# A change to a kernel

A Trainium2 kernel in raw Bass. Each change is traced through the code before it is run; then its result is given, and at the end why.

## The inputs

From the reference program:

~~~python
kernel_name = 'mk_gnn_resnorm_d4_gnn_r16_5ee241'
~~~

The reference program's inputs, by name, type and shape:

~~~text
x: float32 [6250, 16]
src: int32 [200000]
dst: int32 [200000]
edge_attr_16: float32 [200000, 16]
edge_attr_8: float32 [200000, 8]
edge_type_8: int32 [200000]
node_vec1: float32 [6250, 1]
L0_gnn_W_msg: float32 [16, 256]
L0_gnn_b_msg: float32 [256]
L0_gnn_W_attn: float32 [16, 256]
L0_gnn_b_attn: float32 [256]
L1_gnn_W1: float32 [8, 16, 16]
L1_gnn_root1: float32 [16, 16]
L1_gnn_b1: float32 [16]
L1_gnn_W2: float32 [8, 16, 16]
L1_gnn_root2: float32 [16, 16]
L1_gnn_b2: float32 [16]
L2_gnn_W_msg_tp: float32 [16, 8, 16]
L2_gnn_W_msg_lin: float32 [16, 16]
L2_gnn_W_upd_tp: float32 [16, 16, 16]
L2_gnn_W_upd_lin: float32 [16, 16]
L3_gnn_edge_w: float32 [3, 8, 256]
L3_gnn_edge_b: float32 [3, 256]
L3_gnn_root_w: float32 [3, 16, 16]
L3_gnn_root_b: float32 [3, 16]
L3_gnn_bn_gamma: float32 [2, 16]
L3_gnn_bn_beta: float32 [2, 16]
L3_gnn_pred_w: float32 [16, 16]
L3_gnn_pred_b: float32 [16]
~~~

## The kernel

This version passes the check below. Parts that the changes do not touch are left out, as marked.

~~~python
from contextlib import ExitStack
import concourse.bass as bass
from concourse import mybir
F32 = mybir.dt.float32
I32 = mybir.dt.int32
I16 = mybir.dt.int16
BF16 = mybir.dt.bfloat16
F32R = mybir.dt.float32r
ALU = mybir.AluOpType
ACT = mybir.ActivationFunctionType
X = mybir.AxisListType.X
N, D = 6250, 16
EDGES, E = 200000, 200704
NP, NJ, JT = 6272, 56, 49
CH, T = 128, 1568
C2 = D * D
U0 = 4
LASTS = 49
TB0, NB0 = 8, 196
TB, NB = 28, 56
BIG = 1e30
# ... lines 22 to 29 stand in the diff
class Signal:
    def __init__(self, sem):
        self.sem, self.given, self.taken = sem, 0, 0
    def up(self, n=1):
        self.given += n
        return self.sem, n
    def now(self):
        return self.sem, self.given
    def next(self, n=1):
        self.taken += n
        return self.sem, self.taken
class Since:
    def __init__(self, sem):
        self.sem, self.base = sem, 0
    def at(self, n):
        return self.sem, n + self.base
class Blk:
# ... lines 47 to 52 left out
    def exists(self):
        return not isinstance(self.i, int) or 0 <= self.u * self.i + self.k < self.n
    def on(self, d):
        return Blk(self.i, self.k + d, self.n, self.tb, self.u)
    def count(self, per, more):
        return self.i * (self.u * per) + (self.k * per + more)
    def slot(self, per, more):
        return self.i * per + more
    def cols(self):
        return bass.ds(self.i * (self.u * self.tb) + self.k * self.tb, self.tb)
def due(count):
    return not isinstance(count, int) or count > 0
def loop(eng, body, n, tb, first=None, last=None, u=2, tail=1):
    if first:
        first(Blk(0, 0, n, tb, u))
    for k in range(u):
        body(Blk(0, k, n, tb, u))
    with eng.Fori(1, n // u - tail) as i:
        for k in range(u):
            body(Blk(i, k, n, tb, u))
    for i in range(n // u - tail, n // u):
        for k in range(u):
            body(Blk(i, k, n, tb, u))
    if last:
        last(Blk(n // u - 1, u - 1, n, tb, u))
def bc(ap, n, at):
    x = ap.unsqueeze(at)
    shape = list(x.shape)
    shape[at] = n
    return x.to_broadcast(shape)
def flat(ap):
    return ap.rearrange("p j f -> p (j f)")
def program(nc, io, out):
    ctx = ExitStack()
    with ctx:
        def sem(name):
            return ctx.enter_context(nc.semaphore(name))
        def signal(name):
            return Signal(sem(name))
        def sb(name, shape, dt=F32, c=ctx):
            return c.enter_context(nc.sbuf_tensor(name, shape, dt))
        def dram(name, shape, dt=F32):
            return nc.dram_tensor(name, shape, dt, kind="Internal").ap()
        V, S, PE, PO, SP = nc.vector, nc.scalar, nc.tensor, nc.gpsimd, nc.sync
# ... lines 97 to 99 left out
        pick_a = dram("pick_a", (T, 128), I16)
        pick_b = dram("pick_b", (T, 128), I16)
# ... lines 102 to 107 left out
        keep = sb("keep", [CH, T + 1])
# ... lines 109 to 113 left out
        before = sb("chain_mask", [CH, CH])
# ... lines 115 to 129 left out
        PS = ctx.enter_context(nc.psum_tensor("PS", [128, 8, 512], F32))
        xT_ps = PS[:, 0:2, :].rearrange("p b c -> p (b c)")[:, 0:896]
        prod_ps = PS[:, 2:4, :].rearrange("p b c -> p (b c)")[:, 0:896]
        vd, pd = signal("vector_done"), signal("pool_done")
# ... lines 134 to 203 left out
        def setup_pool():
# ... lines 205 to 216 left out
            PO.affine_select(out=ident[:, :], in_=ident[:, :], compare_op=ALU.not_equal, fill=1.0,
                             base=0, pattern=[[-1, 128]], channel_multiplier=1).then_inc(*consts.up())
            PO.affine_select(out=down[0][:, :], in_=down[0][:, :], compare_op=ALU.not_equal, fill=1.0,
                             base=-1, pattern=[[1, 128]], channel_multiplier=-1).then_inc(*consts.up())
            PO.affine_select(out=down[1][:, :], in_=down[1][:, :], compare_op=ALU.not_equal, fill=1.0,
                             base=127, pattern=[[128, 128]], channel_multiplier=-1).then_inc(*consts.up())
            PO.affine_select(out=valid[:, :], in_=valid[:, :], compare_op=ALU.is_ge, fill=0.0,
                             base=N - 1, pattern=[[-128, NJ]], channel_multiplier=-1).then_inc(*consts.up())
            PO.affine_select(out=group_mask[:, :], in_=group_mask[:, :], compare_op=ALU.is_ge, fill=0.0,
                             base=0, pattern=[[-16, 8]], channel_multiplier=1).then_inc(*pd.up())
            PO.wait_ge(*pd.now())
            PO.affine_select(out=group_mask[:, :], in_=group_mask[:, :], compare_op=ALU.is_ge, fill=0.0,
                             base=15, pattern=[[16, 8]], channel_multiplier=-1).then_inc(*consts.up())
# ... lines 230 to 377 left out
        L = ExitStack()
        def pair(name):
            return [sem(f"{name}{k}") for k in TWO]
# ... lines 381 to 412 left out
        def l0_sync():
# ... lines 414 to 427 left out
            def store_sums(b):
# ... lines 429 to 436 left out
            def first(b):
# ... lines 438 to 440 left out
            def body(b):
# ... lines 442 to 463 left out
        def l0_tensor():
            def weigh(b, n, message):
# ... lines 466 to 469 left out
                for r in TWO:
                    row = 32 * (2 * (n % 2) + r)
                    mm = PE.matmul(PS[0:CH, 4 * message + 2 * (n % 2) + r, 0:C2], efT[b.k][row:row + D + 1, n // 2, :],
# ... lines 473 to 648 left out
        def chain_tensor():
            for k in TWO:
                for c in range(3):
                    of = last_s[:, c - 1, 128 * k:128 * k + 128] if c else last_m[:, 128 * k:128 * k + 128]
# ... lines 653 to 719 left out
        L = ExitStack()
        rb = [sb(f"rb{k}", [128, 7, 2 * C2], F32, L) for k in range(7)]
# ... lines 722 to 792 left out
        def times_tensor():
            PE.wait_ge(*bd_up.next())
            PE.wait_ge(*xT_up.next())
            for k in range(7):
                mm = PE.matmul(PS[:, 2 + k // 4, 128 * (k % 4):128 * (k % 4) + 128],
# ... lines 798 to 816 left out
        norm = sb("norm", [CH, T])
        L2 = ExitStack()
        L = ExitStack()
# ... lines 820 to 828 left out
        more = sb("more", [CH, 2, 8], F32, L)
# ... lines 830 to 845 left out
        def coef_pool():
            PO.wait_ge(*lg_clear.next(2))
            PO.affine_select(out=lt[:, :], in_=lt[:, :], compare_op=ALU.is_gt, fill=0.0,
                             base=0, pattern=[[1, CH]], channel_multiplier=-1).then_inc(*lg_up.up())
            PO.affine_select(out=gt[:, :], in_=gt[:, :], compare_op=ALU.is_gt, fill=0.0,
                             base=0, pattern=[[-1, CH]], channel_multiplier=1).then_inc(*lg_up.up())
# ... lines 852 to 860 left out
        def coef_vector():
            V.memset(lt[:, :], 1.0).then_inc(*lg_clear.up())
            V.memset(gt[:, :], 1.0).then_inc(*lg_clear.up())
            V.memset(norm[:, :], 0.0).then_inc(*vd.up())
            for k, of in enumerate((first_of, last_of)):
                V.tensor_scalar(dg[k][:, :], ident[0:CH, 0:CH], of[:, 0:1], None, ALU.mult).then_inc(*v2t.up())
            V.tensor_scalar(isf[:, :], dstf[:, :], first_of[:, 0:1], None, ALU.is_equal).then_inc(*vd.up())
            V.tensor_scalar(isl[:, :], dstf[:, :], last_of[:, 0:1], None, ALU.is_equal).then_inc(*vd.up())
# ... lines 869 to 879 left out
            for k, (row, of) in enumerate(((fr, last_of), (fr, first_of), (lr, last_of), (lr, first_of))):
                V.tensor_scalar(q_[k][:, :], row[:, :], of[:, 0:1], None, ALU.is_equal).then_inc(*vd.up())
# ... lines 882 to 886 left out
            for r in range(8):
                cr = coef_sb[:, :, r]
                V.wait_ge(*vd.now())
                V.tensor_scalar(cnt[:, :], ty[:, :], float(r), None, ALU.is_equal).then_inc(*vd.up())
                V.wait_ge(*vd.now())
                V.tensor_tensor_scan(cnt[:, :], keep[:, 0:T], cnt[:, :], 0.0, ALU.mult, ALU.add).then_inc(*vd.up())
# ... lines 893 to 899 left out
            V.nop().then_inc(*v2t.up())
            V.wait_ge(*t2v.next(2))
            V.tensor_copy(more[:, :, :], PS[0:CH, 2:4, 0:8]).then_inc(*vd.up())
            for r in range(8):
# ... lines 904 to 911 left out
                V.scalar_tensor_tensor(out=cnt[:, :], in0=ty[:, :], scalar=float(r), in1=cr,
                                       op0=ALU.is_equal, op1=ALU.mult).then_inc(*vd.up())
                V.wait_ge(*vd.now())
                V.tensor_tensor(norm[:, :], norm[:, :], cnt[:, :], ALU.add).then_inc(*vd.up())
            V.wait_ge(*vd.now())
            V.tensor_scalar(norm[:, :], norm[:, :], 1.0, None, ALU.max).then_inc(*vd.up())
            V.wait_ge(*vd.now())
            V.reciprocal(norm[:, :], norm[:, :]).then_inc(*vd.up())
            V.wait_ge(*vd.now())
            for r in range(8):
                V.scalar_tensor_tensor(out=coef_sb[:, :, r], in0=ty[:, :], scalar=float(r), in1=norm[:, :],
                                       op0=ALU.is_equal, op1=ALU.mult).then_inc(*co_up.up())
# ... lines 924 to 932 left out
        parts = sb("parts", [128, 2, KT, A9 * D], F32R)
        pick = sb("pick", [128, KT], F32)
        pick_row = sb("pick_row", [128, 1], F32)
# ... lines 936 to 941 left out
        iota_up, before_ps, patch_in, patch_up, patch_out = (signal("iota"), signal("sums_before"), signal("patches_got"),
                                                             signal("patches"), signal("patches_put"))
        def conv_constants_pool():
            PO.iota(pick[:, :], pattern=[[128, KT]], base=0, channel_multiplier=1,
                    allow_small_or_imprecise_dtypes=True).then_inc(*iota_up.up())
            PO.iota(gi[:, :], pattern=[[1, 8]], base=0, channel_multiplier=0,
                    allow_small_or_imprecise_dtypes=True).then_inc(*iota_up.up())
        def conv_constants_vector():
# ... lines 950 to 952 left out
            V.tensor_reduce(pick_row[:, :], gi[:, :], X, ALU.add).then_inc(*vd.up())
        conv_constants_pool()
        conv_constants_vector()
        def split_vector(x):
            big_ = tn[:, 0:JT, :].rearrange("p (a c) f -> p c a f", c=KT)
            src_ = x[:, 0:JT, :].rearrange("p (a c) f -> p c a f", c=KT)
# ... lines 959 to 965 left out
            for c in range(KT):
                V.tensor_copy(parts[:, 0, c, :].rearrange("p (a f) -> p a f", a=A9), big_[:, c, :, :]).then_inc(*vd.up())
                V.tensor_tensor(parts[:, 1, c, :].rearrange("p (a f) -> p a f", a=A9), src_[:, c, :, :],
                                big_[:, c, :, :], ALU.subtract).then_inc(*vd.up())
            V.wait_ge(*vd.now())
        def expand_sync(R, table, rows, weights, always):
# ... lines 972 to 975 left out
            for k in range(7):
                n = min(JT - 8 * k, 8)
                SP.wait_ge(*tab_up.next())
                SP.nop(nofuse=True)
# ... lines 980 to 982 left out
        def expand_vector(R, wide, rows):
            V.wait_ge(*every_up.next(16 * 8 * (R - 7)))
            for q in range(8):
                V.tensor_scalar(wide[:, q, :], every[:, 0:R, :].rearrange("p r o -> p (r o)"),
                                group_mask[:, q:q + 1], None, ALU.mult).then_inc(*wide_up.up())
            turn_vector()
            for k in range(7):
                at = 4 * (k % 2)
                V.wait_ge(*tab_ps.next())
                V.tensor_copy(rows[:, 8 * k:8 * k + 8, :].rearrange("p (q s) n -> p q (s n)", s=2),
                              PS[:, at:at + 4, 0:2 * R * D]).then_inc(*tab_up.up())
        def expand_tensor(R, x, wide):
# ... lines 995 to 997 left out
            for k in range(7):
# ... lines 999 to 1001 left out
                for q in range(4):
                    mm = PE.matmul(PS[:, at + q, 0:2 * R * D], xT[:, 128 * k:128 * k + 128],
                                   wide[:, 2 * q:2 * q + 2, :].rearrange("p s n -> p (s n)"))
                mm.then_inc(*tab_ps.up())
        def expand_nodes(name, x, weights, always=None, split=True):
            R = 9 if always is not None else 8
            table = table9 if always is not None else table8
            L = ExitStack()
            wide = sb(f"{name}wide", [128, 8, R * D], F32, L)
            rows = sb(f"{name}rows", [128, NJ, R * D], F32, L)
            expand_vector(R, wide, rows)
            expand_sync(R, table, rows, weights, always)
            expand_tensor(R, x, wide)
            if split:
                split_vector(x)
            nc.all_engine_barrier()
            L.close()
# ... lines 1019 to 1289 stand in the diff
                PO.wait_ge(*patch_up.next())
                PO.nop(nofuse=True)
                PO.indirect_dma_start(sums, bass.IndirectOffsetOnAxis(ap=patch_sum[:, 0:1], axis=0),
                                      patch_g[:, 0:D], None, bounds_check=lim_s, oob_is_err=False)\
                    .then_inc(*patch_out.up(16))
                PO.wait_ge(*patch_out.now())
                PO.nop(nofuse=True)
                for j in range(JT):
                    PO.indirect_dma_start(agg[:, j, :], None, sums,
                                          bass.IndirectOffsetOnAxis(ap=end_idx[:, j:j + 1], axis=0)).then_inc(s_agg, 16)
            def patch_vector():
                V.wait_ge(*patch_in.next(16))
                V.wait_ge(*before_ps.next())
                V.tensor_tensor(patch_g[:, 0:D], patch_g[:, 0:D], PS[0:CH, 0, 0:D], ALU.add).then_inc(*patch_up.up())
                V.wait_ge(*patch_up.now())
            patch_tensor()
            patch_pool()
# ... lines 1307 to 1309 left out
        def conv_by_source():
            L = ExitStack()
            G = TB // 4
            ix = [sb(f"mix{k}", [CH, TB], I32, L) for k in TWO]
            yg = [sb(f"myg{k}", [CH, TB, 8 * D], F32, L) for k in TWO]
            co = [sb(f"mco{k}", [CH, TB, 8], F32, L) for k in TWO]
            msg = [sb(f"mmsg{k}", [CH, TB, D], F32, L) for k in TWO]
# ... lines 1317 to 1321 left out
            hot = [sb(f"hot{k}", [CH, A7], BF16, L) for k in range(8)]
            io8 = sb("io8", [CH, 8], F32, L)
            mkb = sb("mkb", [CH, TB, 8], BF16, L)
            iob = sb("iob", [CH, A7], I16, L)
# ... lines 1326 to 1328 left out
            m_ix, m_g, m_co = pair("m_ix"), pair("m_g"), pair("m_co")
# ... lines 1330 to 1334 left out
            def first_pool():
                PO.iota(io8[:, :], pattern=[[1, 8]], base=0, channel_multiplier=0,
                        allow_small_or_imprecise_dtypes=True).then_inc(*m_iota.up())
                PO.iota(iob[:, :], pattern=[[1, A7]], base=0, channel_multiplier=0,
# ... lines 1339 to 1346 left out
            def m_sync():
                def load_ix(b):
                    if due(n := b.slot(16 * TB, 0)):
                        SP.wait_ge(m_g[b.k], n)
                        SP.nop(nofuse=True)
                    SP.dma_start(ix[b.k][:, :], dst_cols[:, b.cols()]).then_inc(m_ix[b.k], 16)
                    if due(n := b.on(-2).count(2, 1)):
                        SP.wait_ge(c_rd, n)
                        SP.nop(nofuse=True)
                    SP.dma_start(co[b.k][:, :, :], ea8_c[:, b.cols(), :]).then_inc(m_co[b.k], 16)
                def body(b):
                    if b.on(1).exists():
                        load_ix(b.on(1))
                loop(SP, body, NB, TB, first=load_ix)
            def m_pool():
                def gather(b):
                    PO.wait_ge(m_ix[b.k], b.slot(16, 16))
                    if due(n := b.on(-1).count(2, 0)):
                        PO.wait_ge(c_rd, n)
                    PO.nop(nofuse=True)
# ... lines 1367 to 1371 left out
            def m_tensor():
                def spread(b, q):
                    PE.wait_ge(c_lhs, b.count(3 * G, 3 * q + 3))
                    for r in range(4):
                        PE.wait_ge(c_hot, b.count(TB, 4 * q + r + 1))
                        for part in range(3):
                            for k in TWO:
                                mm = PE.matmul(PS[:, 6 + k, 0:A7 // 2], lhs[(G * b.k + q) % 2][:, r, part, :],
                                               hot[4 * ((G * b.k + q) % 2) + r][:, k * A7 // 2:(k + 1) * A7 // 2],
                                               start=False, stop=False)
                        mm.then_inc(c_ag, 1)
                def body(b):
# ... lines 1384 to 1393 left out
            def m_scalar():
                def body(b):
                    S.wait_ge(c_mk, b.count(1, 1))
                    if due(n := b.on(-1).count(3 * G, 0)):
                        S.wait_ge(c_lhs, n)
                    S.activation(mkx[b.k][:, :, :, :].rearrange("p t a f -> p (t a) f"),
                                 bc(mkb[:, :, :].rearrange("p t a -> p (t a)"), D, 2), ACT.Copy).then_inc(c_mkx, 1)
                    S.wait_ge(c_rd, b.count(2, 2))
                    if due(n := b.count(4, 0)):
                        S.wait_ge(c_ms, n)
                    S.activation(ms[:, :, :], msg[b.k][:, :, :], ACT.Silu, scale=(D * 8) ** -0.5).then_inc(c_ms, 1)
                    for n in range(3):
                        if n:
                            S.wait_ge(c_m3, b.count(2, n))
                        else:
                            S.wait_ge(c_ms, b.count(4, 1))
                        S.activation(m3[b.k][:, :, n, :], ms[:, :, :], ACT.Copy).then_inc(c_ms, 1)
                loop(S, body, NB, TB)
            def m_vector():
# ... lines 1413 to 1417 left out
                def scale_rows(b):
                    V.wait_ge(m_co[b.k], b.slot(16, 16))
                    V.wait_ge(m_g[b.k], b.slot(16 * TB, 16 * TB))
                    prods = yg[b.k][:, :, :].rearrange("p t (r o) -> p t r o", r=8)
                    V.tensor_tensor(prods, prods, bc(co[b.k][:, :, :], D, 3), ALU.mult).then_inc(c_rd, 1)
                def add_up(b):
                    V.wait_ge(c_rd, b.count(2, 1))
                    if due(n := b.on(-1).count(4, 0)):
                        V.wait_ge(c_ms, n)
                    V.tensor_reduce(msg[b.k][:, :, :], yg[b.k][:, :, :].rearrange("p t (r o) -> p t o r", r=8),
                                    X, ALU.add).then_inc(c_rd, 1)
# ... lines 1429 to 1431 left out
                def scatter_operands(b, q):
# ... lines 1433 to 1438 left out
                    for n in range(3):
                        V.tensor_tensor(lhs[(G * b.k + q) % 2][:, :, n, :].rearrange("p t (a f) -> p t a f", a=8),
                                        mkx[b.k][:, 4 * q:4 * q + 4, :, :],
                                        bc(m3[b.k][:, 4 * q:4 * q + 4, n, :], 8, 2), ALU.mult).then_inc(c_lhs, 1)
                    for r in range(4):
                        if due(m := b.count(TB, 4 * q + r - 7)):
                            V.wait_ge(c_ag, m)
                        V.tensor_scalar(hot[4 * ((G * b.k + q) % 2) + r][:, :], iob[:, :], bst[:, 4 * q + r:4 * q + r + 1], None,
                                        ALU.is_equal).then_inc(c_hot, 1)
                def body(b):
# ... lines 1449 to 1589 left out
        def update_tensor():
            PE.wait_ge(*wu_in.next(16))
            for j in range(0, NJ, 2):
                PE.wait_ge(*v2t.next())
                for k in range(4):
                    mm = PE.transpose(PS[:, 0, 128 * k:128 * k + 128], zu[:, 128 * k:128 * k + 128], ident[:, :])
                mm.then_inc(*t2v.up())
                PE.wait_ge(*v2t.next())
                for k in range(4):
                    mm = PE.matmul(PS[:, 4 + k // 2, (j // 2) * D:(j // 2) * D + D], zuT[:, k, :], wu[:, k % 2, :],
# ... lines 1600 to 1707 left out
def kernel(**inputs):
# ... lines 1709 to 1714 left out
    for name in NAMES:
# ... lines 1716 to 1719 left out
        if name == "edge_attr_16":
            turned = np.zeros((T // 4, 4, 32, CH), arr.dtype)
# ... lines 1722 to 1735 left out
~~~

## The check

Each version is built for the chip and then run in the instruction-level simulator with its race detector on. The run must end, and the outputs must be finite and agree with the reference within bounds. A version can fail by a data race, a semaphore race, a deadlock, NaN or inf, wrong values, a read of memory that it has not written, or a refusal by the build. The simulator fills memory that was never written with NaN and refuses most reads of bytes that still belong to an earlier tile. The race detector takes semaphore waits and drains, with what follows from them, as order. Queue order serves between TensorE's matmuls and transposes, except in the row-tile case below; on another engine it does not order a compute instruction's write after an earlier compute instruction's read, whatever the distance. It also counts as data races, when nothing orders them, two engines on one PSUM bank and 32-partition quadrant, reads included; two matmuls from different row tiles of one tiling mode into one bank and quadrant; and two Pool instructions in which different Q7 cores both read or both write the same 16 partitions, the cores being counted from each operand's start partition. A wait on an engine's compute instruction covers its earlier compute instructions. Most reads of SBUF or PSUM bytes last written under another tensor's name are refused, padding included.

## Change 1, to the kernel above

~~~diff
--- before.py
+++ after.py
@@ -22,8 +22,8 @@
 SKIP = 1 << 20
 A7 = 784
 TBC, NBC = 56, 28
-NG, HG = 36, 5
-HALF = ((0, 3), (3, 5))
+NG, HG = 24, 8
+NPK = TBC - NG
 A9, KT = 7, 7
 EPS = 1e-5
 TWO = range(2)
@@ -1019,271 +1019,358 @@
         c_ix, c_co, c_st = pair("c_ix"), pair("c_co"), pair("c_st")
         h_ra, h_rb = pair("h_ra"), pair("h_rb")
         c_ix, c_co, c_st, h_ra, h_rb = ([Since(x) for x in two_] for two_ in (c_ix, c_co, c_st, h_ra, h_rb))
-        c_sc, c_tr, c_msg, c_run = Since(sem("c_sc")), Since(sem("c_tr")), Since(sem("c_msg")), Since(sem("c_run"))
-        h_oh, h_g, h_mk = Since(sem("h_oh")), Since(sem("h_pg")), Since(sem("h_mk"))
-        h_sel, h_cp = Since(sem("h_sel")), Since(sem("h_cp"))
+        c_sc, c_pr, c_al, c_tr, c_msg = (Since(sem(n)) for n in ("c_sc", "c_pr", "c_al", "c_tr", "c_msg"))
+        c_kp, c_cr, c_run, c_tp = (Since(sem(n)) for n in ("c_kp", "c_cr", "c_run", "c_tp"))
+        h_oh, h_cv, h_g, h_mk, h_sel = (Since(sem(n)) for n in ("h_oh", "h_cv", "h_pg", "h_mk", "h_sel"))
+        c_gs = [[Since(x) for x in pair(n)] for n in ("c_typed_rows", "c_rows")]
         LOOP = dict(n=NBC, tb=TBC)
-        def par(b, q):
-            return (HG * b.k + q) % 2
         def conv(no, name, edge, both=False):
             L = ExitStack()
             R = 9 if both else 8
             Y0 = 0 if both else NG
-            MS, TR = (1, 3) if both else (2, 2)
+            NSC, NTR = (6, 13) if both else (0, 6)
             index_c = src_c if both else typed
             table = table9 if both else table8.rearrange("n (r o) -> (n r) o", o=D)
             ix = [sb(f"{name}ix{k}", [CH, NG], I32, L) for k in TWO]
             co = [sb(f"{name}co{k}", [CH, TBC - Y0, 8], F32, L) for k in TWO]
             yr = None if both else [sb(f"{name}yr{k}", [CH, NG, D], F32, L) for k in TWO]
             yg = [sb(f"{name}yg{k}", [CH, TBC - Y0, R * D], F32, L) for k in TWO]
-            msg = [sb(f"{name}msg{k}", [CH, TBC, D], F32, L) for k in TWO]
-            run = [sb(f"{name}run{k}", [CH, TBC, D], F32, L) for k in TWO]
-            WD = [512 * (z - a) for a, z in HALF]
-            hot_ = [sb(f"{name}hot{k}", [128, KT, WD[k]], F32R, L) for k in TWO]
-            ra = [sb(f"{name}ra{k}", [128, WD[k]], I16, L) for k in TWO]
-            rb2 = [sb(f"{name}rb{k}", [128, WD[k]], I16, L) for k in TWO]
+            run = [sb(f"{name}run{k}", [CH, D, TBC], F32, L) for k in TWO]
+            turned = [sb(f"{name}turned{k}", [CH, TBC, D], F32, L) for k in TWO]
+            kp = [sb(f"{name}kp{k}", [CH, D, TBC], F32, L) for k in TWO]
+            hb = [sb(f"{name}hb{k}", [128, KT, 1024], BF16, L) for k in TWO]
+            hot_ = [sb(f"{name}hot{k}", [128, KT, 512], F32R, L) for k in TWO]
+            ra = [sb(f"{name}ra{k}", [128, 2048], I16, L) for k in TWO]
+            rb2 = [sb(f"{name}rb{k}", [128, 2048], I16, L) for k in TWO]
             mx = [dstf[0:A9 * D, 512 * k:512 * k + 512] for k in TWO]
-            c_g = pair(f"{name}_g")
+            c_g = c_gs[both]
             sums_c = sums[0:E, :].rearrange("(p t) f -> p t f", p=CH)
             def groups(b, more):
                 return b.count(HG, more)
             def some(b, first, n):
                 return bass.ds(b.i * (2 * TBC) + b.k * TBC + first, n)
+            def weighed(q):
+                bank = (6, 0)[q % 2]
+                return PS[:, bank:bank + 2, :].rearrange("p g (t c) -> p (g t) c", c=256)
             def conv_sync():
-                def load_ix(b):
-                    if due(n := b.slot(16 * NG, 0)):
-                        SP.wait_ge(c_g[b.k], n)
-                        SP.nop(nofuse=True)
-                    SP.dma_start(ix[b.k][:, :], index_c[:, some(b, 0, NG)]).then_inc(c_ix[b.k].sem, 16)
-                def load_co(b):
-                    if due(n := b.on(-2).count(1, 1)):
-                        SP.wait_ge(*c_sc.at(n))
-                        SP.nop(nofuse=True)
-                    SP.dma_start(co[b.k][:, :, :], edge[:, some(b, Y0, TBC - Y0), :]).then_inc(c_co[b.k].sem, 16)
                 def rows(b, half, from_):
-                    return from_[some(b, NG + 4 * HALF[half][0], 4 * (HALF[half][1] - HALF[half][0])), :]\
-                        .rearrange("(a t) c -> a (t c)", a=1).to_broadcast([128, WD[half]])
+                    return from_[some(b, NG + 16 * half, 16), :].rearrange("(a t) c -> a (t c)", a=1).to_broadcast([128, 2048])
                 def load_low(b, half):
-                    if due(n := b.on(-1).count(2 * KT, KT + KT * half)):
+                    if due(n := b.on(-1).count(4 * KT, 2 * KT * half + 2 * KT)):
                         SP.wait_ge(*h_oh.at(n))
                         SP.nop(nofuse=True)
                     SP.dma_start(rb2[half][:, :], rows(b, half, pick_b)).then_inc(h_rb[half].sem, 16)
                 def load_high(b, half):
-                    if due(n := groups(b.on(-1), HALF[half][1])):
+                    if due(n := groups(b.on(-1), 4 * half + 4)):
                         SP.wait_ge(*h_mk.at(n))
                         SP.nop(nofuse=True)
                     SP.dma_start(ra[half][:, :], rows(b, half, pick_a)).then_inc(h_ra[half].sem, 16)
+                def load_ix(b):
+                    if due(n := b.slot(16 * NG, 0)):
+                        SP.wait_ge(*c_g[b.k].at(n))
+                        SP.nop(nofuse=True)
+                    SP.dma_start(ix[b.k][:, :], index_c[:, some(b, 0, NG)]).then_inc(c_ix[b.k].sem, 16)
+                def load_co(b):
+                    if due(n := groups(b.on(-2), HG)):
+                        SP.wait_ge(*c_pr.at(n))
+                        SP.nop(nofuse=True)
+                        if both:
+                            SP.wait_ge(*c_sc.at(b.on(-2).count(NSC, NSC)))
+                            SP.nop(nofuse=True)
+                    SP.dma_start(co[b.k][:, :, :], edge[:, some(b, Y0, TBC - Y0), :]).then_inc(c_co[b.k].sem, 16)
                 def store_sums(b):
-                    SP.wait_ge(*c_run.at(b.count(D, D)))
+                    SP.wait_ge(*c_tp.at(b.count(1, 1)))
                     SP.nop(nofuse=True)
-                    SP.dma_start(sums_c[:, b.cols(), :], run[b.k][:, :, :]).then_inc(c_st[b.k].sem, 16)
-                def picks_ahead(nx):
-                    if nx.on(1).exists():
-                        load_low(nx.on(1), 1)
-                def picks_after(nx):
-                    if nx.on(1).exists():
-                        load_high(nx.on(1), 0)
-                    if nx.on(2).exists():
-                        load_low(nx.on(2), 0)
-                    if nx.on(1).exists():
-                        load_high(nx.on(1), 1)
+                    SP.dma_start(sums_c[:, b.cols(), :], turned[b.k][:, :, :]).then_inc(c_st[b.k].sem, 16)
                 def first(b):
-                    load_low(b, 0)
-                    load_low(b, 1)
-                    load_high(b, 0)
-                    load_high(b, 1)
-                    load_ix(b)
-                    load_ix(b.on(1))
-                    load_co(b)
-                    load_co(b.on(1))
-                    load_low(b.on(1), 0)
-                    picks_ahead(b)
-                    picks_after(b)
+                    for half in TWO:
+                        load_low(b, half)
+                        load_high(b, half)
+                    for k in TWO:
+                        load_ix(b.on(k))
+                        load_co(b.on(k))
+                    for half in TWO:
+                        load_low(b.on(1), half)
+                        load_high(b.on(1), half)
                 def body(b):
-                    if b.on(2).exists():
+                    more = b.on(2).exists()
+                    if more:
                         load_ix(b.on(2))
+                        load_low(b.on(2), 0)
                     if b.on(-1).exists():
                         store_sums(b.on(-1))
-                    if b.on(1).exists():
-                        picks_ahead(b.on(1))
-                    if b.on(2).exists():
+                    if more:
                         load_co(b.on(2))
-                    if b.on(1).exists():
-                        picks_after(b.on(1))
-                loop(SP, body, **LOOP, first=first, last=store_sums, tail=2)
+                        load_high(b.on(2), 0)
+                        load_low(b.on(2), 1)
+                        load_high(b.on(2), 1)
+                loop(SP, body, **LOOP, first=first, last=store_sums)
                 for k in TWO:
                     SP.wait_ge(*c_st[k].at(16 * NBC // 2))
             def conv_pool():
                 def gather(b):
                     PO.wait_ge(*c_ix[b.k].at(b.slot(16, 16)))
                     PO.nop(nofuse=True)
-                    if due(n := b.on(-2).count(MS, MS)):
+                    if due(n := b.on(-2).count(2, 2)):
                         PO.wait_ge(*c_msg.at(n))
                         PO.nop(nofuse=True)
                     for q in range(NG):
                         to = yg[b.k][:, q, :] if both else yr[b.k][:, q, :]
                         PO.indirect_dma_start(to, None, table, bass.IndirectOffsetOnAxis(ap=ix[b.k][:, q:q + 1], axis=0))\
-                            .then_inc(c_g[b.k], 16)
+                            .then_inc(c_g[b.k].sem, 16)
                 loop(PO, gather, **LOOP)
             def conv_tensor():
-                def pick_rows(b, n):
-                    q, third = n // 3, n % 3
-                    half = int(q >= HALF[1][0])
-                    if third == 0:
-                        PE.wait_ge(*h_oh.at(b.count(2 * KT, KT + KT * half)))
+                def pick_rows(b, q, m0, m1):
+                    if m0 == 0:
+                        PE.wait_ge(*h_cv.at(groups(b, q + 1)))
                         if due(m := groups(b, q - 1)):
                             PE.wait_ge(*h_mk.at(m))
-                    at = 512 * (q - HALF[half][0])
-                    for m in range((14 * third + 2) // 3, (14 * third + 16) // 3):
-                        mm = PE.matmul(PS[0:A9 * D, 4 + par(b, q), :], parts[:, m % 2, m // 2, :],
-                                       hot_[half][:, m // 2, at:at + 512], start=(m == 0), stop=(m == 2 * KT - 1))
-                    if third == 2:
+                    for m in range(m0, m1):
+                        mm = PE.matmul(PS[0:A9 * D, 4 + q % 2, :], parts[:, m % 2, m // 2, :],
+                                       hot_[q % 2][:, m // 2, :], start=(m == 0), stop=(m == 2 * KT - 1))
+                    if m1 == 2 * KT:
                         mm.then_inc(h_g.sem, 1)
                 def weigh_rows(b, q):
                     PE.wait_ge(*h_mk.at(groups(b, q + 1)))
                     if due(n := groups(b, q - 1)):
-                        PE.wait_ge(*h_cp.at(n))
+                        PE.wait_ge(*(c_al if both else c_pr).at(n))
                     for r in range(4):
-                        mm = PE.matmul(PS[:, (6, 0)[par(b, q)] + r // 2, R * D * (r % 2):R * D * (r % 2) + R * D],
-                                       mx[par(b, q)][:, 128 * r:128 * r + 128],
+                        mm = PE.matmul(weighed(q)[:, r, 0:R * D], mx[q % 2][:, 128 * r:128 * r + 128],
                                        every[0:A9 * D, 0:R, :].rearrange("p r o -> p (r o)"))
                     mm.then_inc(h_sel.sem, 1)
+                def steps(nx, b):
+                    for q in range(HG):
+                        if nx:
+                            pick_rows(nx, q, 0, 9)
+                        if q:
+                            if nx:
+                                weigh_rows(nx, q - 1)
+                        elif b:
+                            weigh_rows(b, HG - 1)
+                        if nx:
+                            pick_rows(nx, q, 9, 2 * KT)
                 def first(b):
-                    for q in range(HG):
-                        for n in range(3):
-                            pick_rows(b, 3 * q + n)
-                            if q and n == 0:
-                                weigh_rows(b, q - 1)
+                    steps(b, None)
                 def body(b):
-                    nx = b.on(1) if b.on(1).exists() else None
-                    if nx:
-                        pick_rows(nx, 0)
-                    weigh_rows(b, HG - 1)
-                    if nx:
-                        for n in range(1, 3 * HG):
-                            pick_rows(nx, n)
-                            if n > 1 and n % 3 == 0:
-                                weigh_rows(nx, n // 3 - 1)
+                    steps(b.on(1) if b.on(1).exists() else None, b)
                 loop(PE, body, **LOOP, first=first)
             def conv_scalar():
-                def copy_rows(b, q):
-                    S.wait_ge(*h_sel.at(groups(b, q + 1)))
-                    if due(n := b.on(-2).count(MS, MS)):
-                        S.wait_ge(*c_msg.at(n))
-                    at, bank = NG - Y0 + 4 * q, (6, 0)[par(b, q)]
-                    S.activation(yg[b.k][:, at:at + 4, :].rearrange("p (g t) n -> p g (t n)", g=2),
-                                 PS[0:CH, bank:bank + 2, 0:2 * R * D], ACT.Copy).then_inc(h_cp.sem, 1)
+                def widen(b, q):
+                    S.wait_ge(*h_oh.at(b.count(4 * KT, KT * (q // 2) + KT)))
+                    if due(n := groups(b, q - 1)):
+                        S.wait_ge(*h_g.at(n))
+                    at = 512 * (q % 2)
+                    S.activation(hot_[q % 2][:, :, :], hb[q // 2 % 2][:, :, at:at + 512], ACT.Copy).then_inc(h_cv.sem, 1)
+                def copy_always(b, q):
+                    if both:
+                        S.wait_ge(*c_pr.at(groups(b, q + 1)))
+                        S.activation(yg[b.k][:, NG + 4 * q:NG + 4 * q + 4, 8 * D:], weighed(q)[:, :, 8 * D:9 * D], ACT.Copy)\
+                            .then_inc(c_al.sem, 1)
+                def keeps(b):
+                    if due(n := b.on(-2).count(1, 1)):
+                        S.wait_ge(*c_run.at(n))
+                    S.activation(kp[b.k][:, :, 1:], bc(keep[:, some(b, 1, TBC - 1)], D, 1), ACT.Copy).then_inc(c_kp.sem, 1)
+                def turn(b):
+                    S.wait_ge(*c_run.at(b.count(1, 1)))
+                    if due(n := b.slot(16, 0)):
+                        S.wait_ge(*c_st[b.k].at(n))
+                    S.activation(turned[b.k][:, :, :], run[b.k][:, :, :].rearrange("p f t -> p t f"), ACT.Copy)\
+                        .then_inc(c_tp.sem, 1)
+                def steps(nx, b):
+                    for p in range(HG):
+                        if p < HG - 1:
+                            if nx:
+                                widen(nx, p + 1)
+                        elif nx and nx.on(1).exists():
+                            widen(nx.on(1), 0)
+                        if p == 0 and b:
+                            copy_always(b, HG - 1)
+                        if p == 1 and b and b.on(-1).exists():
+                            turn(b.on(-1))
+                        if p == 2 and b:
+                            keeps(b)
+                        if p and nx:
+                            copy_always(nx, p - 1)
                 def first(b):
-                    for q in range(HG - 1):
-                        copy_rows(b, q)
+                    widen(b, 0)
+                    steps(b, None)
                 def body(b):
-                    copy_rows(b, HG - 1)
-                    if b.on(1).exists():
-                        for q in range(HG - 1):
-                            copy_rows(b.on(1), q)
-                loop(S, body, **LOOP, first=first)
+                    steps(b.on(1) if b.on(1).exists() else None, b)
+                loop(S, body, **LOOP, first=first, last=turn)
             def conv_vector():
-                def one_hot(b, half):
-                    V.wait_ge(*h_rb[half].at(b.count(16, 16)))
-                    if due(n := groups(b.on(-1), HALF[half][1])):
-                        V.wait_ge(*h_g.at(n))
-                    for c in range(KT):
-                        V.tensor_scalar(hot_[half][:, c, :], rb2[half][:, :], pick[:, c:c + 1], None, ALU.is_equal)\
-                            .then_inc(h_oh.sem, 1)
+                def one_hot(b, j, c):
+                    if j > 3:
+                        b, j = b.on(1), j - 4
+                    if not b.exists():
+                        return
+                    if c == 0:
+                        if j % 2 == 0:
+                            V.wait_ge(*h_rb[j // 2].at(b.count(16, 16)))
+                        if due(n := groups(b, 2 * j - 2)):
+                            V.wait_ge(*h_cv.at(n))
+                    V.tensor_scalar(hb[j % 2][:, c, :], rb2[j // 2][:, 1024 * (j % 2):1024 * (j % 2) + 1024], pick[:, c:c + 1], None,
+                                    ALU.is_equal).then_inc(h_oh.sem, 1)
+                def one_hots(nx, p, n):
+                    if nx and n < 3 + p % 2:
+                        one_hot(nx, (p + 3) // 2 if p % 2 else (p + 2) // 2, n if p % 2 else 4 + n)
                 def mask(b, q):
-                    half = int(q >= HALF[1][0])
-                    if q == HALF[half][0]:
-                        V.wait_ge(*h_ra[half].at(b.count(16, 16)))
+                    if q % 4 == 0:
+                        V.wait_ge(*h_ra[q // 4].at(b.count(16, 16)))
                     V.wait_ge(*h_g.at(groups(b, q + 1)))
                     if due(n := groups(b, q - 1)):
                         V.wait_ge(*h_sel.at(n))
-                    at = 512 * (q - HALF[half][0])
-                    V.scalar_tensor_tensor(out=mx[par(b, q)][:, :], in0=ra[half][0:A9 * D, at:at + 512],
-                                           scalar=pick_row[0:A9 * D, 0:1], in1=PS[0:A9 * D, 4 + par(b, q), :],
+                    V.scalar_tensor_tensor(out=mx[q % 2][:, :], in0=ra[q // 4][0:A9 * D, 512 * (q % 4):512 * (q % 4) + 512],
+                                           scalar=pick_row[0:A9 * D, 0:1], in1=PS[0:A9 * D, 4 + q % 2, :],
                                            op0=ALU.is_equal, op1=ALU.mult).then_inc(h_mk.sem, 1)
-                def scale_rows(b):
-                    V.wait_ge(*c_co[b.k].at(b.slot(16, 16)))
-                    V.wait_ge(*h_cp.at(groups(b, HG)))
-                    if both:
-                        V.wait_ge(c_g[b.k], b.slot(16 * NG, 16 * NG))
-                    prods = yg[b.k][:, :, 0:8 * D].rearrange("p t (r o) -> p t r o", r=8)
-                    V.tensor_tensor(prods, prods, bc(co[b.k][:, :, :], D, 3), ALU.mult).then_inc(c_sc.sem, 1)
-                def add_halves(b):
+                def scale_picked(b, q):
+                    V.wait_ge(*h_sel.at(groups(b, q + 1)))
+                    if q == 0:
+                        V.wait_ge(*c_co[b.k].at(b.slot(16, 16)))
+                        if due(n := b.on(-2).count(2, 2)):
+                            V.wait_ge(*c_msg.at(n))
+                    ts = slice(NG - Y0 + 4 * q, NG - Y0 + 4 * q + 4)
+                    V.tensor_tensor(yg[b.k][:, ts, 0:8 * D].rearrange("p t (r o) -> p t r o", r=8),
+                                    weighed(q)[:, :, 0:8 * D].rearrange("p t (r o) -> p t r o", r=8),
+                                    bc(co[b.k][:, ts, :], D, 3), ALU.mult).then_inc(c_pr.sem, 1)
+                def scale_gathered(b, n):
+                    ts = slice(4 * n, 4 * n + 4)
+                    if n == 0:
+                        V.wait_ge(*c_g[b.k].at(b.slot(16 * NG, 16 * NG)))
+                        V.wait_ge(*c_co[b.k].at(b.slot(16, 16)))
+                    prods = yg[b.k][:, ts, 0:8 * D].rearrange("p t (r o) -> p t r o", r=8)
+                    V.tensor_tensor(prods, prods, bc(co[b.k][:, ts, :], D, 3), ALU.mult).then_inc(c_sc.sem, 1)
+                def halve(b, ts, width):
                     y = yg[b.k]
-                    V.wait_ge(*c_sc.at(b.count(1, 1)))
-                    V.tensor_tensor(y[:, :, 0:4 * D], y[:, :, 0:4 * D], y[:, :, 4 * D:8 * D], ALU.add).then_inc(c_tr.sem, 1)
-                def add_up(b):
+                    V.tensor_tensor(y[:, ts, 0:width], y[:, ts, 0:width], y[:, ts, width:2 * width], ALU.add)\
+                        .then_inc(c_tr.sem, 1)
+                def by_feature(b, ts):
+                    return run[b.k][:, :, ts].rearrange("p f t -> p t f")
+                def run_free(b):
+                    if due(n := b.on(-2).count(1, 1)):
+                        V.wait_ge(*c_tp.at(n))
+                    if due(n := b.on(-1).count(1, 1)):
+                        V.wait_ge(*c_cr.at(n))
+                def add_both(b, k):
                     y = yg[b.k]
-                    V.wait_ge(*c_tr.at(b.count(TR, 1)))
-                    V.tensor_tensor(y[:, :, 0:2 * D], y[:, :, 0:2 * D], y[:, :, 2 * D:4 * D], ALU.add).then_inc(c_tr.sem, 1)
-                    if due(n := b.on(-1).count(D, 0)):
+                    if k < 6:
+                        scale_gathered(b, k)
+                    elif k < 13:
+                        n = k - 6
+                        if n < 3:
+                            V.wait_ge(*c_sc.at(b.count(NSC, 2 * n + 2)))
+                        else:
+                            V.wait_ge(*c_pr.at(groups(b, 2 * n - 4)))
+                        halve(b, slice(8 * n, 8 * n + 8), 4 * D)
+                    elif k < 17:
+                        n = k - 13
+                        V.wait_ge(*c_tr.at(b.count(NTR, (14 * n + 21) // 8)))
+                        halve(b, slice(14 * n, 14 * n + 14), 2 * D)
+                    elif k < 19:
+                        n = k - 17
+                        V.wait_ge(*c_tr.at(b.count(NTR, 9 + 2 * n)))
+                        halve(b, slice(28 * n, 28 * n + 28), D)
+                    elif k < 21:
+                        n = k - 19
+                        V.wait_ge(*c_tr.at(b.count(NTR, 12 + n)))
+                        if n == 0:
+                            run_free(b)
+                        else:
+                            V.wait_ge(*c_al.at(groups(b, HG)))
+                        ts = slice(28 * n, 28 * n + 28)
+                        V.tensor_tensor(by_feature(b, ts), y[:, ts, 0:D], y[:, ts, 8 * D:], ALU.add).then_inc(c_msg.sem, 1)
+                    elif k == 21:
+                        carry_in(b)
+                    elif k == 22:
+                        by_destination(b)
+                def add_typed(b, k):
+                    y = yg[b.k]
+                    if k == 0:
+                        V.wait_ge(*c_g[b.k].at(b.slot(16 * NG, 16 * NG)))
+                        run_free(b)
+                        V.tensor_tensor(by_feature(b, slice(0, NG)), yr[b.k][:, :, :], bc(norm[:, some(b, 0, NG)], D, 2),
+                                        ALU.mult).then_inc(c_msg.sem, 1)
+                    elif k < 5:
+                        V.wait_ge(*c_pr.at(groups(b, 2 * k)))
+                        halve(b, slice(8 * k - 8, 8 * k), 4 * D)
+                    elif k < 7:
+                        n = k - 5
+                        V.wait_ge(*c_tr.at(b.count(NTR, 2 + 2 * n)))
+                        halve(b, slice(16 * n, 16 * n + 16), 2 * D)
+                    elif k == 7:
+                        V.wait_ge(*c_tr.at(b.count(NTR, 6)))
+                        V.tensor_tensor(by_feature(b, slice(NG, TBC)), y[:, :, 0:D], y[:, :, D:2 * D], ALU.add)\
+                            .then_inc(c_msg.sem, 1)
+                    elif k == 8:
+                        carry_in(b)
+                    elif k == 9:
+                        by_destination(b)
+                def carry_in(b):
+                    V.wait_ge(*c_msg.at(b.count(2, 2)))
+                    if due(n := b.count(1, 0)):
                         V.wait_ge(*c_run.at(n))
-                    if both:
-                        V.wait_ge(*c_tr.at(b.count(TR, 2)))
-                        V.tensor_tensor(y[:, :, 0:D], y[:, :, 0:D], y[:, :, D:2 * D], ALU.add).then_inc(c_tr.sem, 1)
-                        V.wait_ge(*c_tr.at(b.count(TR, 3)))
-                        V.tensor_tensor(msg[b.k][:, :, :], y[:, :, 0:D], y[:, :, 8 * D:], ALU.add).then_inc(c_msg.sem, 1)
-                    else:
-                        V.wait_ge(c_g[b.k], b.slot(16 * NG, 16 * NG))
-                        V.tensor_tensor(msg[b.k][:, 0:NG, :], yr[b.k][:, :, :], bc(norm[:, some(b, 0, NG)], D, 2), ALU.mult)\
-                            .then_inc(c_msg.sem, 1)
-                        V.wait_ge(*c_tr.at(b.count(TR, 2)))
-                        V.tensor_tensor(msg[b.k][:, NG:, :], y[:, :, 0:D], y[:, :, D:2 * D], ALU.add).then_inc(c_msg.sem, 1)
+                    V.scalar_tensor_tensor(out=run[b.k][:, :, 0], in0=run[1 - b.k][:, :, TBC - 1], scalar=keep[:, some(b, 0, 1)],
+                                           in1=run[b.k][:, :, 0], op0=ALU.mult, op1=ALU.add).then_inc(c_cr.sem, 1)
                 def by_destination(b):
-                    V.wait_ge(*c_msg.at(b.count(MS, MS)))
-                    if due(n := b.count(D, 0)):
-                        V.wait_ge(*c_run.at(n))
-                    if due(n := b.slot(16, 0)):
-                        V.wait_ge(*c_st[b.k].at(n))
-                    for f in range(D):
-                        V.tensor_tensor_scan(run[b.k][:, :, f], keep[:, b.cols()], msg[b.k][:, :, f],
-                                             run[1 - b.k][:, TBC - 1, f:f + 1], ALU.mult, ALU.add).then_inc(c_run.sem, 1)
+                    V.wait_ge(*c_cr.at(b.count(1, 1)))
+                    V.wait_ge(*c_kp.at(b.count(1, 1)))
+                    sums_ = run[b.k][:, :, :].rearrange("p f t -> p (f t)")
+                    V.tensor_tensor_scan(sums_, kp[b.k][:, :, :].rearrange("p f t -> p (f t)"), sums_, 0.0, ALU.mult, ALU.add)\
+                        .then_inc(c_run.sem, 1)
+                def steps(nx, b):
+                    for p in range(HG):
+                        one_hots(nx, p, 0)
+                        if b:
+                            if both:
+                                add_both(b, 3 * p)
+                            else:
+                                add_typed(b, p)
+                        one_hots(nx, p, 1)
+                        if b and both:
+                            add_both(b, 3 * p + 1)
+                        one_hots(nx, p, 2)
+                        if nx:
+                            mask(nx, p)
+                        if b and both:
+                            add_both(b, 3 * p + 2)
+                        one_hots(nx, p, 3)
+                        if p == 0:
+                            if b:
+                                scale_picked(b, HG - 1)
+                        elif nx:
+                            scale_picked(nx, p - 1)
+                    if b and not both:
+                        add_typed(b, 8)
+                        add_typed(b, 9)
                 def first(b):
-                    one_hot(b, 0)
-                    one_hot(b, 1)
-                    for q in range(HG):
-                        mask(b, q)
-                        if q == 2:
-                            one_hot(b.on(1), 0)
+                    for c in range(KT):
+                        one_hot(b, 0, c)
+                    for c in range(4):
+                        one_hot(b, 1, c)
+                    steps(b, None)
                 def body(b):
-                    nx = b.on(1) if b.on(1).exists() else None
-                    if b.on(-1).exists():
-                        by_destination(b.on(-1))
-                    if nx:
-                        mask(nx, 0)
-                        one_hot(nx, 1)
-                    scale_rows(b)
-                    if nx:
-                        mask(nx, 1)
-                    add_halves(b)
-                    if nx:
-                        mask(nx, 2)
-                    if b.on(2).exists():
-                        one_hot(b.on(2), 0)
-                    add_up(b)
-                    if nx:
-                        mask(nx, 3)
-                        mask(nx, 4)
-                loop(V, body, **LOOP, first=first, last=by_destination)
+                    steps(b.on(1) if b.on(1).exists() else None, b)
+                loop(V, body, **LOOP, first=first)
             for k in TWO:
                 V.memset(run[k][:, :, :], 0.0).then_inc(*vd.up())
+                V.memset(kp[k][:, :, 0:1], 0.0).then_inc(*vd.up())
             V.wait_ge(*vd.now())
             conv_sync()
             conv_pool()
             conv_tensor()
             conv_scalar()
             conv_vector()
-            for of, per in ((c_ix, 16), (c_co, 16), (c_st, 16)):
-                for k in TWO:
-                    of[k].base += per * NBC // 2
+            for of in c_ix + c_co + c_st:
+                of.base += 16 * NBC // 2
             for of in h_ra + h_rb:
                 of.base += 16 * NBC
-            for of, per in ((c_sc, 1), (c_tr, TR), (c_msg, MS), (c_run, D), (h_oh, 2 * KT), (h_g, HG), (h_mk, HG),
-                            (h_sel, HG), (h_cp, HG)):
+            for of in c_g:
+                of.base += 16 * NG * NBC // 2
+            for of, per in ((c_sc, NSC), (c_pr, HG), (c_al, HG * both), (c_tr, NTR), (c_msg, 2), (c_kp, 1), (c_cr, 1), (c_run, 1),
+                            (c_tp, 1), (h_oh, 4 * KT), (h_cv, HG), (h_g, HG), (h_mk, HG), (h_sel, HG)):
                 of.base += per * NBC
             nc.all_engine_barrier()
             def patch_tensor():
-                PE.matmul(PS[0:CH, 0, 0:D], before[:, :], run[1][:, TBC - 1, :]).then_inc(*before_ps.up())
+                PE.matmul(PS[0:CH, 0, 0:D], before[:, :], run[1][:, :, TBC - 1]).then_inc(*before_ps.up())
             def patch_pool():
                 PO.indirect_dma_start(patch_g[:, 0:D], None, sums,
                                       bass.IndirectOffsetOnAxis(ap=patch_sum_src[:, 0:1], axis=0)).then_inc(*patch_in.up(16))
~~~

### Trace

1. Hunks in order.
   - Constants: `NG, HG = 24, 8`, `NPK = 32`; `HALF` and `par` go.
   - Semaphores: `c_pr, c_al, c_kp, c_cr, c_tp, h_cv` are added, `h_cp` goes, and `c_gs` is shared across convs with a base.
   - Buffers: `msg` goes; `run` becomes [CH, D, TBC]; `turned`, `kp` and `hb` (BF16) are new; `hot_` shrinks to 512 columns; `ra`/`rb2` are 2048 wide.
   - PSUM: picks use banks 4/5, `weighed` uses 6-7 or 0-1 in 256-column slots.
   - SP, PE, ScalarE and VectorE schedules are rewritten; the 16 scans become a carry plus one flat scan.
   - The bases and `patch_tensor` follow.

2. Space, `both`, bytes per partition. New: ix 192, co 3584, yg 64512, run, turned and kp 7168 each, hb 28672, hot_ 28672, ra and rb2 8192 each, 163520 in all. Old: 288 + 3584 + 64512 + 7168 + 7168 + 71680 + 10240 = 164640. The new set is smaller; typed shrinks yg as well.

3. Shapes. Picked tokens are 24..55: two halves of 16, each 16*128 = 2048 columns. `ra[q // 4]` at 512*(q%4) is tokens 24+4q. `weighed(q)[:, r, 0:R*D]` is bank + r//2 at 256*(r%2); 144 fits in 256.

4. One-hot schedule. `first` does j=0 whole and j=1 c 0-3. p=0 gives j=1 c 4-6, p=1 j=2 c 0-3, p=2 c 4-6, p=3 and 4 j=3, p=5 and 6 the next block's j=0, p=7 its j=1 c 0-3. That is 28 per block, agreeing with base `4 * KT`.
   - hb overwrite: `h_cv.at(groups(b, 2 * j - 2))` means widens of chunk j-2 are done.
   - widen waits `KT * (q // 2) + KT` on h_oh, and h_g for pick q-2 before rewriting `hot_[q % 2]`.
   - rb2 reload waits 2*KT*half + 2*KT of the previous block, the last reader of that half.

5. PSUM conflicts. Pick q writes bank 4+q%2 after h_mk shows mask q-2 done. Weigh q waits c_al (both) or c_pr (typed) for q-2. Does the ScalarE read in `copy_always` meet VectorE's read of the same bank and quadrant? It waits `c_pr` q+1, so that read has finished; VectorE's next group is on the other banks. With c_al, PE inherits c_pr through ScalarE. HG = 8 is even, so parity carries across blocks. The open pick group and the interleaved weigh group sit in different banks, so no start flag clears the other's written bits.

6. Deadlock, body b. VectorE p=0: mask(nx,0) needs pick(nx,0), which needs widen(nx,0) (ScalarE p=7 of the body before, after one_hot at p=6). PE's weigh(b,7) between the pick parts needs mask(b,7) and group b,5, all earlier. VectorE p=1 needs widen(nx,1), ScalarE p=0's first item. ScalarE then waits scale_picked(b,7), which is at the end of VectorE p=0 and does not need it. p=3 needs widen 3 (ScalarE p=2), preceded by copy_always(nx,0), which needs scale_picked at p=1. p=5 needs widen 5 and p=7 widen 7, likewise earlier. No cycle there.

7. SP against VectorE. VectorE p=5 needs load_low(b+2,0): SP must have passed body b-1 (mask(b,7), earlier), gather b, and chunk 1 of b+1 (p=0). load_low(b+1,1), needed at p=1, follows load_co(b+1), which needs c_pr and c_sc of b-1, and mask(b,3): all in VectorE's body b-1. Store(b-1) waits turn(b-1), ScalarE p=1 of body b, on c_run from body b-1. In `first`, load_low(1,0) needs only chunk 1 of block 0.

8. Last trips. The register loop ends at i=12, b=25; b+2 = 27 exists, so tail 1 suffices. Turns 0..26 happen in bodies and 27 in `last`: 28. SP stores likewise.

9. Reductions, both. Level 1 waits c_sc 2, 4, 6, then c_pr 2, 4, 6, 8. Level 2 waits (14n+21)//8 = 2, 4, 6, 7 for token ends 14, 28, 42, 56. Level 3 waits 9 and 11; the message waits 12 and 13. NTR = 13. Typed: c_pr 2..8, c_tr 2, 4, 6; NTR = 6.

10. Suspicion: message n=0 covers tokens 0..27, whose always part for 24..27 is written by ScalarE, yet only n=1 waits c_al. Is it ordered? weigh(b,2) waited c_al 1 and raised h_sel; VectorE's scale_picked(b,2) waited that h_sel well before k=19. So the write is ordered transitively.

11. yg reuse. scale_picked(b,0) waits both messages of b-2; copy_always follows it through c_pr; the gather waits the same c_msg. `load_co` waits every reader of co, including c_sc for `both`.

12. run. `run_free` waits turn(b-2) and carry(b-1), the last readers of run[b.k]. carry_in waits c_msg 2b+2 and scan b-1. b=0 reads run[1], memset to 0. The scan waits c_cr and c_kp. kp column 0 is memset and waited; columns 1..55 come from keep columns 56b+1 on, and ScalarE rewrites them only after scan b-2. With kp=0 at t=0 each feature restarts from a value holding the carry, so the sums equal those of the old 16 scans. `turned` waits store b-2.

13. DMA counters. Each next load on h_rb, h_ra, c_ix, c_co or c_st is issued only after a consumer waited the full earlier count, so two transfers never fill one count. The Trainium skill's rule of one semaphore per in-flight slot holds. The c_g base adds 16*24*14 per conv of its kind; c_al adds `HG * both` per block.

14. Operands. scale_picked has one PSUM input; the skill's limit of one for VectorE holds. ScalarE writes F32R from BF16 zeros and ones, exact. `keep[:, some(b, 0, 1)]` is a per-partition scalar at a register offset; the Trainium skill does not say whether the builder takes that. `Blk`'s constructor is left out; the old code indexed by `on()` blocks the same way.

15. patch_tensor reads run[1][:, :, 55] after the barrier, written by block 27's scan.

16. No fault was found. The riskiest access is ScalarE's always part read by message n=0, closed by `PE.wait_ge(*(c_al if both else c_pr).at(n))` and VectorE's h_sel wait. The residual risk is a builder refusal of the register-offset scalar. A pass is the forecast.

Verdict before the run: it passes the check (chance of passing: 77 in 100).

### Result

The version passed the check. It also gave the right result on a Trainium2 chip.

## Why change 1 passed

A near version failed with a data race:

~~~text
PsumBankConflict: PSUM bank conflict (core 0): DVE READ(PS) and the earlier Activation READ(PS) both use PSUM bank 6, partitions 0-31, and nothing orders them: the earlier instruction is Activation instruction #1247 and engine DVE is only synchronized with Activation instructions through #1245.
Prior Instruction I-15814 : ACT Activation wait:S[h_sel]>=449 out=[dt.float32@c0yg0_set+3584:[[8064, 128], [144, 4], [1, 16]]] in=[dt.float32@PS_set+3200:[[4096, 128], [256, 4], [1, 16]], 0, 1, 0] func=ActivationFunctionType.Copy  update:S[c_al]++1
[cut]
~~~

From that version to this one:

~~~diff
--- before.py
+++ after.py
@@ -1134,7 +1134,5 @@
                     PE.wait_ge(*h_mk.at(groups(b, q + 1)))
                     if due(n := groups(b, q - 1)):
-                        PE.wait_ge(*c_pr.at(n))
-                        if both:
-                            PE.wait_ge(*c_al.at(n))
+                        PE.wait_ge(*(c_al if both else c_pr).at(n))
                     for r in range(4):
                         mm = PE.matmul(weighed(q)[:, r, 0:R * D], mx[q % 2][:, 128 * r:128 * r + 128],
@@ -1166,7 +1164,5 @@
                 def copy_always(b, q):
                     if both:
-                        S.wait_ge(*h_sel.at(groups(b, q + 1)))
-                        if due(n := b.on(-2).count(2, 2)):
-                            S.wait_ge(*c_msg.at(n))
+                        S.wait_ge(*c_pr.at(groups(b, q + 1)))
                         S.activation(yg[b.k][:, NG + 4 * q:NG + 4 * q + 4, 8 * D:], weighed(q)[:, :, 8 * D:9 * D], ACT.Copy)\
                             .then_inc(c_al.sem, 1)
@@ -1239,6 +1235,6 @@
                 def scale_gathered(b, n):
                     ts = slice(4 * n, 4 * n + 4)
-                    V.wait_ge(*c_g[b.k].at(b.slot(16 * NG, 64 * n + 64)))
                     if n == 0:
+                        V.wait_ge(*c_g[b.k].at(b.slot(16 * NG, 16 * NG)))
                         V.wait_ge(*c_co[b.k].at(b.slot(16, 16)))
                     prods = yg[b.k][:, ts, 0:8 * D].rearrange("p t (r o) -> p t r o", r=8)
~~~

The likeliest break was two readers of one weighed group. `copy_always` on ScalarE and `scale_picked` on VectorE both read `weighed(q)`, in the same PSUM banks and quadrants. In the near version `copy_always` waited `S.wait_ge(*h_sel.at(groups(b, q + 1)))`, and `scale_picked` waits the same count, so neither read followed the other.

The message shows ScalarE waiting `S[h_sel]>=449`: base 2 × 224 plus 1, so block 0, q = 0. Its input starts at 3200 = 6 × 512 + 128, which is bank 6, column `8 * D`. Its output offset 3584 = 24 × 144 + 128 agrees. VectorE was synchronized only through #1245, and the read is #1247. The VectorE instruction is not named; likely it is `scale_picked(b, 0)`.

Here `S.wait_ge(*c_pr.at(groups(b, q + 1)))` puts ScalarE's read after VectorE's. VectorE returns to those banks at q + 2, after a weigh that waited for that `c_al`. The removed `c_msg` wait is still implied: `scale_picked` at q = 0 takes it before raising `c_pr`.

The deciding rule comes from the check and the message, and the Trainium skill's PSUM page agrees: two engines on one bank and quadrant collide, ScalarE read with VectorE read included. The near version on a chip: not run.

The trace in hindsight. The forecast was right. Step 5 decided it: it asked about ScalarE's and VectorE's reads of one bank and closed that with `c_pr` q+1, the exact line the near version lacked.

One phrase misleads. Step 2, "typed shrinks yg as well": against the old version typed `yg` grows, from 20480 bytes (2 × 20 × 128 × 4) to 32768 (2 × 32 × 128 × 4). It is smaller only against `both`, 64512, so the space verdict stands. The other recounted numbers hold.

Step 14 left one doubt, the scalar `keep[:, some(b, 0, 1)]` at a register offset; the build took it. Step 14 also leaned on `Blk`'s left-out constructor.

To carry over. When a change lets ScalarE and VectorE both read one PSUM result, check that one engine's read waits for the other's completion, not only that both wait for the matmul, and that the bank's next write waits for the later reader.
